# A change to a kernel

A Trainium2 kernel in raw Bass. Each change is traced through the code before it is run; then its result is given, and at the end why.

## The inputs

From the reference program:

~~~python
kernel_name = 'mk_gnn_resnorm_d4_gnn_r64_8df693'
~~~

The reference program's inputs, by name, type and shape:

~~~text
x: float32 [100000, 64]
src: int32 [25000]
dst: int32 [25000]
edge_attr_16: float32 [25000, 16]
edge_weight: float32 [25000]
L0_gnn_W1: float32 [64, 80]
L0_gnn_W2: float32 [64, 64]
L0_gnn_attn: float32 [128]
L0_gnn_bias: float32 [64]
L1_gnn_W_phys: float32 [64, 64]
L1_gnn_W_neur: float32 [64, 64]
L1_gnn_att_w: float32 [128]
L1_gnn_channel_fusion: float32 []
L1_gnn_mlp_w1: float32 [128, 64]
L1_gnn_mlp_b1: float32 [128]
L1_gnn_mlp_w2: float32 [64, 128]
L1_gnn_mlp_b2: float32 [64]
L1_gnn_ln1_g: float32 [64]
L1_gnn_ln1_b: float32 [64]
L1_gnn_ln2_g: float32 [64]
L1_gnn_ln2_b: float32 [64]
L2_gnn_W: float32 [64, 64]
L2_gnn_b: float32 [64]
~~~

## The kernel

This version passes the check below. Parts that the changes do not touch are left out, as marked.

~~~python
import concourse.bass as bass
from concourse import mybir
from contextlib import ExitStack
fp32 = mybir.dt.float32
i32 = mybir.dt.int32
ALU = mybir.AluOpType
ACT = mybir.ActivationFunctionType
AX = mybir.AxisListType
def gnn_resnorm_kernel(nc, x, src, dst, edge_attr, edge_weight, W1, W2, attn, bias0, W_phys, W_neur, att_w,
                       fusion, mlp_w1, mlp_b1, mlp_w2, mlp_b2, ln1_g, ln1_b, ln2_g, ln2_b, L2_W, L2_b, out):
    N, D = x.shape
    E, DE = edge_attr.shape
    HID = mlp_w1.shape[0]
    P = 125
    TC = E // P
    GC = 8
    NG = TC // GC
# ... lines 18 to 20 left out
    GE = GC * P
    NB = 1024
    NBLK = -(-N // NB)
    RW = 136
# ... lines 25 to 27 left out
    SKIP = float(1 << 22)
    FLAT = 1 << 15
    MAGIC = float(3 << 22)
    HALF = N // 2
# ... lines 32 to 41 left out
    x0tab, x2tab, x2none, x3tab = (dram(n, (r, D)) for n, r in (("x0tab", E + 1), ("x2tab", E), ("x2none", E), ("x3tab", E)))
    stab = dram("stab", (E, RW))
    carried = [dram(f"carried{l}", (2, TC, w * D)) for l, w in enumerate((1, 2, 1, 1))]
    ctx = ExitStack()
    with ctx:
        def sb(name, shape, dt=fp32):
            return ctx.enter_context(nc.sbuf_tensor(name, shape, dt))
        names = {}
        def S(name):
            if name not in names:
                names[name] = ctx.enter_context(nc.semaphore(name))
            return names[name]
        u = sb("u", [128, TC * RW])
        xs = u[:, 0:TC * D].rearrange("p (t d) -> p t d", d=D)
        xd = u[:, TC * D:2 * TC * D].rearrange("p (t d) -> p t d", d=D)
        rr = u[:, :].rearrange("p (t w) -> p t w", w=RW)
        rdst, rsrc, rmisc = rr[:, :, 0:D], rr[:, :, D:2 * D], rr[:, :, 2 * D:RW]
# ... lines 59 to 61 left out
        tail = u[:, 2 * TC * D:TC * RW]
        wk = sb("wk", [128, 2 * GE + 2 * GC * 2 * D + 2 * GC * RW])
        sr = [wk[:, GE * j:GE * j + GE] for j in range(2)]
        msg = [wk[:, 2 * GE + 1024 * j:2 * GE + 1024 * j + 1024] for j in range(2)]
        rec = [wk[:, 2 * GE + 2048 + GC * RW * j:2 * GE + 2048 + GC * RW * (j + 1)] for j in range(2)]
        w_ = [wk[:, 512 * j:512 * j + 512] for j in range(12)]
        LANES = range(NL)
        b_x1, b_h, b_s = ([sb(f"{n}{l}", [128, 512]) for l in LANES] for n in ("b_x1", "b_h", "b_s"))
        b_gl = [sb(f"b_gl{l}", [128, 1024]) for l in LANES]
        e_a, e_b, e_c, e_d, q_a, q_b = (sb(n, [128, 512]) for n in ("e_a", "e_b", "e_c", "e_d", "q_a", "q_b"))
        ring = [e_b, e_c, e_d]
        ea_t = [q_a[:, 0:128], q_a[:, 128:256]]
        br_ = [0]
        def in_tail(cols):
            br_[0] += cols
            return tail[0:QB, br_[0] - cols:br_[0]]
        def br3(a):
            return a.rearrange("q (h p) -> q h p", h=2)
        same_in, next_in, pen_in, penn_in, head, tailf = (in_tail(2 * P) for _ in range(6))
        head_pen, tail_pen, lastf, sc_b, m1, m2 = (
            sb(n, [QB, 2 * P])[:, :] for n in ("head_pen", "tail_pen", "lastf", "sc_b", "m1", "m2"))
        ew_b = rec[1][0:QB, 0:2 * P]
        vb = sb("vb", [QB, 2, 128])
        fl4 = sb("fl4", [QB, 4, 2])
        ends = sb("ends", [128, 4])
        ends_i = sb("ends_i", [128, 4])
        carry_b = sb("carry_b", [QB, 2])
# ... lines 89 to 95 stand in the diff
            "score", "ew", "disd", "spos_f", "fidx_f", "hd_s", "tl_s"))
        diss = score
        alpha = sb("alpha", [P, 2, TC])
        hw = sb("hw", [128, TC, 4])
        hwf = hw[:, :, :].rearrange("p t k -> p (t k)")
        ones, rowbuf_i = hwf[:, 0:128], hwf[0:1, 128:640]
        w_e = sb("w_e", [128, Q, 128])
        wef = w_e[0:1, :, :].rearrange("p q c -> p (q c)")
        prow, rowbuf = wef[:, 0:2 * TC].rearrange("p (f c) -> p f c", f=2), hwf[0:1, 0:TC + 1]
        sdot, vsum, rs_c = (sb(n, [P, 2, GC]) for n in ("sdot", "vsum", "rs_c"))
        r5c = sb("r5c", [P, TC])
        r6c = r5c
        ident, blk_j, blk_c = (sb(n, [128, 128]) for n in ("ident", "blk_j", "blk_c"))
        wt = sb("wt", [128, 5, 128])
        W2R, W1X, L2R, W1T, DG2 = range(5)
        sgn = tail[:, 1500:1516]
        wpn = sb("wpn", [128, D])
        w2c = sb("w2c", [128, D])
        att = sb("att", [128, 2, 2])
        vec = sb("vec", [128, 20])
        B0, G1, LB1, G2, LB2, MB2, MB1, L2B, FUS, EPSV, EPS2, CB0, CR, CT, C2, HB1, FUN = range(17)
        rowc = sb("rowc", [128, 4, D])
        R_ATT0, R_ATT1, R_B0, R_C2 = range(4)
        neg2 = sb("neg2", [1, 2])
        ps = ctx.enter_context(nc.psum_tensor("ps", [128, 8 * 512], fp32))
# ... lines 121 to 123 left out
        e0, e1 = bank(6), bank(7)
# ... lines 125 to 147 left out
        def unit(key, rank, text, after=(), **deps):
# ... lines 149 to 403 left out
        def gathered(phase, g):
            n = NG * phase + g
            return S(f"gathered{n % 2}"), 128 * (n // 2 + 1)
        def ringed(n):
            return S(f"ringed{n % 3}"), 128 * (n // 3 + 1)
        steps = [0]
        def stepped(ins):
            steps[0] += 1
            ins.then_inc(S("dve_step"), 1)
            return steps[0]
        def settled(dve):
            dve.wait_ge(S("dve_step"), steps[0])
# ... lines 416 to 552 left out
        def dense_row(n):
            return min(n * NB, N - NB)
# ... lines 555 to 569 left out
        def src_pe(pe, l, m, t, g):
# ... lines 571 to 575 left out
            for q in range(Q):
                last_t = nc.tensor.transpose(pB[l][:, P * q:P * q + P], xs[0:P, GC * g + 2 * q:GC * g + 2 * q + 2, :],
# ... lines 578 to 630 left out
        def dst_pe(pe, l, m, t, g):
# ... lines 632 to 636 left out
            for q in range(Q):
                last_t = nc.tensor.transpose(pB[l][:, P * q:P * q + P], xd[0:P, GC * g + 2 * q:GC * g + 2 * q + 2, :],
# ... lines 639 to 690 left out
        def dst_dve(dve, l, m, t, g):
# ... lines 692 to 696 left out
            nc.vector.tensor_tensor(mv[:, :, 0, :], xs[0:P, GC * g:GC * g + GC, :], bc(grp(alpha[:, 0, :], g), D), ALU.mult)
            nc.vector.tensor_tensor(mv[:, :, 1, :], xs[0:P, GC * g:GC * g + GC, :], bc(grp(alpha[:, 1, :], g), D), ALU.mult)
# ... lines 699 to 706 left out
            r = rec[g % 2][0:P, :].rearrange("p (c w) -> p c w", w=RW)
            if g >= 2:
                dve.wait_ge(S(f"placed{g % 2}"), 128 * (g // 2))
                dve.wait_ge(S("x2_st"), 32 * (g - 1))
            else:
                nc.vector.memset(r[:, :, 2 * D + 4:RW], 0.0)
            for j, a in enumerate((ew, disd, spos_f, fidx_f)):
# ... lines 714 to 716 left out
        def dst_sp(sp, l, m, t, g):
            yield max(t["x"], at["src", g]["out"] + 5, at["u4", g - 2]["t"] + 14.5 if g >= 2 else 0)
            r = rec[g % 2][0:P, :].rearrange("p (c w) -> p c w", w=RW)
            if g >= 2:
                sp.wait_ge(S(f"placed{g % 2}"), 128 * (g // 2))
# ... lines 722 to 728 left out
            in_two(sp, table3(x2tab, g), r[:, :, 0:D], S("x2_st"))
# ... lines 730 to 751 left out
        def sum_pe(pe, n, t):
            pe.wait_ge(S("made"), n + 1)
            pe.wait_ge(S(f"edges_in{n % 2}"), 32 * (n // 2 + 1))
            pe.wait_ge(S("e0_free"), use("e0", t))
# ... lines 756 to 762 left out
        def main_pe(pe, n, t):
# ... lines 764 to 767 left out
            pe.wait_ge(S("e0_free"), use("e0", t["sum"]) + 1)
# ... lines 769 to 776 left out
        def main_act(act, n, t):
# ... lines 778 to 782 left out
            nc.scalar.activation(e_a[:, 0:EW], e0[:, 0:EW], ACT.Identity).then_inc(S("e0_free"), 1)
        def l0_pe(pe, t, g):
            yield t["xt"]
            pe.wait_ge(*gathered(0, g))
            pe.wait_ge(S("e0_free"), use("e0", t["xt"]))
            for q in range(Q):
                last_t = nc.tensor.transpose(e0[:, P * q:P * q + P], xs[0:P, GC * g + 2 * q:GC * g + 2 * q + 2, :], ident[0:P, 0:P])
# ... lines 790 to 792 left out
            pe.wait_ge(S("e0_free"), use("e0", t["et"]))
            nc.tensor.transpose(e0[:, 0:P], ea_t[g % 2][0:P, :], ident[0:P, 0:P]).then_inc(S("l0_et"), 1)
            yield t["f"]
            pe.wait_ge(S("e0_free"), use("e0", t["et"]) + 1)
# ... lines 797 to 805 left out
            pe.wait_ge(S("e0_free"), use("e0", t["s"]))
# ... lines 807 to 809 left out
        def l0_act(act, t, g):
# ... lines 811 to 814 left out
            nc.scalar.activation(e_a[:, 0:EW], e0[:, 0:EW], ACT.Identity).then_inc(S("e0_free"), 1)
            yield t["ec"]
            act.wait_ge(S("l0_et"), g + 1)
            nc.scalar.activation(e_b[:, 0:P], e0[:, 0:P], ACT.Identity).then_inc(S("e0_free"), 1)
# ... lines 819 to 823 left out
        def l0_dve(dve, t, g):
# ... lines 825 to 832 left out
            nc.vector.tensor_copy(grp(score, g), e0[0:P, 0:GC]).then_inc(S("e0_free"), 1)
# ... lines 834 to 841 left out
        def dot_row(dve, a, scratch, r, g):
            k = stepped(nc.vector.tensor_tensor(t3(scratch[0:P, :]), a, row8(r), ALU.mult))
            dve.wait_ge(S("dve_step"), k)
            dotted[0] = stepped(nc.vector.tensor_reduce(grp(r5c, g), t3(scratch[0:P, :]), AX.X, ALU.add))
        dotted = [0]
        def l0d_dve(dve, t, g):
            yield t["a"]
            dve.wait_ge(*gathered(1, g))
            a = xd[0:P, GC * g:GC * g + GC, :]
            dve.wait_ge(S("dve_step"), dotted[0])
            k = stepped(nc.vector.scalar_tensor_tensor(t3(q_b[0:P, :]), a, 0.01, a, ALU.mult, ALU.max))
            yield t["b"]
            dve.wait_ge(S("dve_step"), k)
            dot_row(dve, t3(q_b[0:P, :]), q_b, R_ATT0, g)
        def main0_dve(dve, n, t):
            g = n
            yield t["msg"]
            message(dve, n, xs, alpha[:, 1, :], g)
# ... lines 860 to 869 left out
            a = xd[0:P, GC * g:GC * g + GC, :]
            nc.vector.tensor_tensor(a, a, t3(a0[0:P, :]), ALU.add).then_inc(S("xd_sum"), 1)
        def main0_sp(sp, n, t):
            yield t["out"] + 1
            sp.wait_ge(S("e1_free"), use("e1", t["rows"]) + 1)
            in_two(sp, table(x0tab, n), (e_b, e_c)[n % 2][0:P, :], S(f"x0_st{n % 2}"))
# ... lines 876 to 879 left out
        def xd1_dve(dve, t, g):
            a = xd[0:P, GC * g:GC * g + GC, :]
# ... lines 882 to 893 left out
        def xd1_act(act, t, g):
            yield t["sq"]
            act.wait_ge(S("dst_centred"), 2 * g + 2)
            nc.scalar.activation(q_b[0:P, :], xd[0:P, GC * g:GC * g + GC, :].rearrange("p c d -> p (c d)"),
# ... lines 898 to 902 left out
        def x1s_dve(dve, t, g):
            a = xs[0:P, GC * g:GC * g + GC, :]
            yield t["add"]
            dve.wait_ge(*ringed(g))
            nc.vector.tensor_tensor(a, a, t3(ring[g % 3][0:P, :]), ALU.add).then_inc(S("xs_sum"), 1)
# ... lines 908 to 916 left out
        def x1s_act(act, t, g):
# ... lines 918 to 921 left out
            nc.scalar.activation(q_a[0:P, :], xs[0:P, GC * g:GC * g + GC, :].rearrange("p c d -> p (c d)"),
# ... lines 923 to 927 left out
        def prep_pe(pe, t, k, vc):
            yield t["pa"]
            pe.wait_ge(S("flags"), 2 * k + 1)
            pe.wait_ge(S("e0_free"), use("e0", t["pa"]))
# ... lines 932 to 936 left out
            pe.wait_ge(S("e0_free"), use("e0", t["pb"]))
# ... lines 938 to 941 left out
                    last_f = nc.tensor.matmul(o, fl4[:, f, h:h + 1].broadcast_to((QB, D)), ident[0:QB, 0:QB], start=True, stop=True)
            last_f.then_inc(S("prep_ps"), 1)
        def prep_dve(dve, t, k, vc):
            step = [0]
            def own(ins):
                step[0] = stepped(ins)
            def ready():
                dve.wait_ge(S("dve_step"), step[0])
            yield t["a"]
            dve.wait_ge(S("lists_in"), 48 * (k + 1))
            nc.vector.tensor_copy(vb[:, :, P:P + 1], vb[:, :, 0:1])
            nc.vector.tensor_copy(vb[:, :, P + 1:P + 2], vb[:, :, P - 1:P]).then_inc(S("flags"), 1)
            own(nc.vector.tensor_tensor(br3(m1), vb[:, :, 0:P], br3(m1), ALU.is_equal))
            own(nc.vector.tensor_tensor(br3(m2), vb[:, :, 0:P], br3(m2), ALU.is_equal))
            yield t["b"]
            dve.wait_ge(S("flags"), 2 * k + 1)
            own(nc.vector.tensor_tensor(fl4[:, CW, :], vb[:, :, P], vb[:, :, P + 1], ALU.is_equal))
            ready()
            nc.vector.tensor_copy(fl4[:, CONT, :], br3(m1)[:, :, 0])
            nc.vector.tensor_copy(fl4[:, CONTN, :], br3(m2)[:, :, P - 1])
            nc.vector.tensor_tensor(fl4[:, CWN, :], fl4[:, CW, :], br3(m2)[:, :, P - 1], ALU.mult)
            nc.vector.tensor_tensor(fl4[:, CW, :], fl4[:, CW, :], br3(m1)[:, :, 0], ALU.mult).then_inc(S("flags"), 1)
            yield t["h"]
            own(nc.vector.tensor_tensor(br3(head), vb[:, :, 0:P], vb[:, :, P:P + 1].broadcast_to((QB, 2, P)), ALU.is_equal))
            own(nc.vector.tensor_tensor(br3(tailf), vb[:, :, 0:P], vb[:, :, P + 1:P + 2].broadcast_to((QB, 2, P)), ALU.is_equal))
# ... lines 967 to 973 stand in the diff
            if k == 0:
                nc.vector.tensor_scalar(lastf, m2, -1.0, 1.0, ALU.mult, ALU.add)
                nc.vector.tensor_scalar(head_pen, head, 1.0, -NEG, ALU.subtract, ALU.mult)
                nc.vector.tensor_scalar(tail_pen, tailf, 1.0, -NEG, ALU.subtract, ALU.mult)
                nc.vector.tensor_copy(same_in, m1)
                own(nc.vector.tensor_copy(next_in, m2))
                ready()
                nc.vector.memset(br3(same_in)[:, :, 0:1], 0.0)
                own(nc.vector.memset(br3(next_in)[:, :, P - 1:P], 0.0))
                ready()
                nc.vector.tensor_scalar(pen_in, same_in, 1.0, -NEG, ALU.subtract, ALU.mult)
                nc.vector.tensor_scalar(penn_in, next_in, 1.0, -NEG, ALU.subtract, ALU.mult)
                dve.wait_ge(S("flags"), 2)
                own(nc.vector.tensor_scalar(pcont[:, 0, :], fl4[:, CONT, :], 1.0, -NEG, ALU.subtract, ALU.mult))
                own(nc.vector.tensor_scalar(pcont[:, 1, :], fl4[:, CONTN, :], 1.0, -NEG, ALU.subtract, ALU.mult))
            yield t["f"]
            dve.wait_ge(S("prep_ps"), 2 * k + 2)
            nc.vector.tensor_copy(rflags[:, 0:2, :].rearrange("d f c -> d (f c)"), e0[0:D, 0:2 * TC]).then_inc(S("e0_free"), 1)
            nc.vector.tensor_copy(rflags[:, 2:4, :].rearrange("d f c -> d (f c)"), e1[0:D, 0:2 * TC]).then_inc(S("e1_free"), 1)
        def lists_sp(sp, t, k, lst):
            yield t
            sp.wait_ge(S("list_st"), 32 * (k + 1))
            if k:
                sp.wait_ge(S("carry_fb"), 2)
                sp.wait_ge(S("prep2_done"), 1)
            for o, a in ((1, vb[:, :, 0:P]), (0, br3(m1)), (2, br3(m2))):
                sp.dma_start(a, lst[o:o + E].rearrange("(h q p) -> q h p", h=2, q=QB)).then_inc(S("lists_in"), 16)
# ... lines 1001 to 1019 left out
        def softmax_pe(pe, t, m):
            yield t["t"]
            pe.wait_ge(S("scored"), m + 1)
            pe.wait_ge(S("e0_free"), use("e0", t["t"]))
# ... lines 1024 to 1028 left out
            for j, (step, arrays) in enumerate((("wt", (m1, m2)),) if m == 0 else (("wt", (m1, m2)), ("wt2", (m1, m2)))):
# ... lines 1030 to 1032 left out
                if j == 0:
                    pe.wait_ge(S("e0_free"), use("e0", t[step]))
# ... lines 1035 to 1045 left out
        def softmax_dve(dve, t, m):
            step = [0]
            def own(ins):
                step[0] = stepped(ins)
                dve.wait_ge(S("dve_step"), step[0])
# ... lines 1051 to 1071 left out
            nc.vector.tensor_copy(sc_b, e0[0:QB, 0:2 * P]).then_inc(S("e0_free"), 1)
            yield t["max"]
            dve.wait_ge(S("e0_free"), use("e0", t["t"]) + 1)
# ... lines 1075 to 1083 left out
            for h in range(2):
                ins = nc.vector.scalar_tensor_tensor(br3(m1)[:, h, :], br3(head_pen)[:, h, :] if m == 0 else br3(head_pen)[:, h, :],
# ... lines 1086 to 1096 left out
            for h in range(2):
                ins = nc.vector.scalar_tensor_tensor(br3(m2)[:, h, :], br3(tail_pen)[:, h, :], carry_b[:, h:h + 1],
# ... lines 1099 to 1112 left out
            for h in range(2):
                ins = nc.vector.scalar_tensor_tensor(br3(m1)[:, h, :], br3(head)[:, h, :], carry_b[:, h:h + 1], br3(m1)[:, h, :],
# ... lines 1115 to 1126 left out
            for h in range(2):
                ins = nc.vector.scalar_tensor_tensor(br3(m1)[:, h, :], br3(tailf)[:, h, :], carry_b[:, h:h + 1], br3(m1)[:, h, :],
# ... lines 1129 to 1142 left out
            nc.vector.tensor_copy(alpha[:, 1, :], e0[0:P, 0:TC]).then_inc(S("e0_free"), 1)
# ... lines 1144 to 1153 left out
        def ends_pe(pe, t, layer):
            a, k = (xs, xs, rdst, rdst)[layer], (2, 4, 2, 2)[layer]
# ... lines 1156 to 1158 left out
            if layer < 3:
                yield t["b0"]
                pe.wait_ge(S("weights"), layer + 1)
                pe.wait_ge(S("e0_free"), use("e0", t["b0"]))
# ... lines 1163 to 1169 left out
            else:
                for g in GROUPS:
                    yield t[f"b{g}"]
                    if g == 0:
                        pe.wait_ge(S("weights"), layer + 1)
                        pe.wait_ge(S("e0_free"), use("e0", t["b0"]))
                    pe.wait_ge(*gathered(3, g))
# ... lines 1177 to 1179 left out
        def carry_tiles(layer):
            return (e_b, e_c, e_d) if layer == 0 else (rec[0][:, 0:512], rec[1][:, 0:512], rec[0][:, 512:1024])
# ... lines 1182 to 1193 left out
        def carry_dve(dve, t, layer):
# ... lines 1195 to 1204 left out
            for w in range(nw):
# ... lines 1206 to 1209 left out
                for n, (i, j) in enumerate(halves):
# ... lines 1211 to 1213 left out
                    dve.wait_ge(S("dve_step"), stepped(ins))
                for n, (i, j) in reversed(list(enumerate(halves))):
                    src_h = part(2 * w)[0][:, n, :] if k == 4 else part(0)[0]
                    start = 0.0 if n == len(halves) - 1 else q_b[0:D, o + j:o + j + 1]
                    ins = nc.vector.tensor_tensor_scan(q_b[0:D, o + i:o + j][:, ::-1], rflags[:, CWN, i:j][:, ::-1], src_h[:, ::-1], start,
                                                       ALU.mult, ALU.add)
                    dve.wait_ge(S("dve_step"), stepped(ins))
                nc.vector.tensor_tensor(f_[0:D, TC * w:TC * w + TC], q_a[0:D, o:o + TC], rflags[:, CONT, :], ALU.mult)
                ins = nc.vector.tensor_tensor(b_[0:D, TC * w:TC * w + TC], q_b[0:D, o + 1:o + 1 + TC], rflags[:, CONTN, :], ALU.mult)
            ins.then_inc(S("carry_fb"), 1)
            nc.vector.nop().then_inc(S("e0_free"), 1)
            if layer == 1:
                nc.vector.nop().then_inc(S("e1_free"), 1)
            yield t["copy"]
            dve.wait_ge(S("carry_ps"), layer + 1)
            nc.vector.tensor_copy(rows_[0:QB, 0:4 * nw * D], e1[0:QB, 0:4 * nw * D]).then_inc(S("e1_free"), 1)
        def carry_sp(sp, t, layer):
            nw = 2 if layer == 1 else 1
            rows_ = carry_tiles(layer)[2]
            yield t["copy"] + 1
            sp.wait_ge(S("e1_free"), use("e1", t["t"]) + 1)
            for f in range(2):
                sp.dma_start(carried[layer][f].rearrange("(h q) c -> q h c", h=2),
                             rows_[0:QB, 2 * nw * D * f:2 * nw * D * (f + 1)].rearrange("q (h c) -> q h c", h=2)).then_inc(
                    S("carried_st"), 16)
        def l2w_dve(dve, t):
            yield t["t"]
# ... lines 1241 to 1248 stand in the diff
        def l3w_dve(dve, t):
            yield t["t"]
            dve.wait_ge(S("ends_ps"), 3)
            nc.vector.tensor_tensor(hw[0:P, :, 0], rmisc[0:P, :, 0], hd_s[:, :], ALU.mult)
            nc.vector.tensor_tensor(hw[0:P, :, 1], rmisc[0:P, :, 0], tl_s[:, :], ALU.mult).then_inc(S("weights"), 1)
        def rload_sp(sp, t, g):
            yield t["t"]
            if g == 0:
                for j in range(2):
                    sp.wait_ge(S(f"placed{j}"), 128 * ((NG + 1 - j) // 2))
                sp.wait_ge(S("summed"), 2 * NG)
                sp.wait_ge(S("prep2_done"), 2)
            in_two(sp, rr[0:P, GC * g:GC * g + GC, :].rearrange("p k w -> p (k w)"), table(stab, g), S(f"r_in{g // 5}"))
        def main2_dve(dve, n, t):
            g = n - 2 * NG
            yield t["msg"]
            message(dve, n, rdst, disd, g)
            yield t["same"]
            same_of(dve, n, vcs, g)
            a = rdst[0:P, GC * g:GC * g + GC, :]
            yield t["cen"]
            nc.vector.tensor_tensor(a, a, row8(R_C2), ALU.add).then_inc(S("dst_centred"), 1)
            yield t["var"]
            dve.wait_ge(S("dst_sq"), NG + g + 1)
# ... lines 1273 to 1275 left out
            k = stepped(nc.vector.reciprocal(sdot[:, 0, :], rs_c[:, 0, :]))
            nc.vector.tensor_tensor(a, a, bc(rs_c[:, 0, :], D), ALU.mult).then_inc(S("x3_none"), 1)
            dve.wait_ge(S("dve_step"), k)
# ... lines 1279 to 1281 left out
            dve.wait_ge(*gathered(2, g))
            uu = t3((q_a, q_b)[g % 2][0:P, :])
            nc.vector.tensor_tensor(uu, t3(e1[0:P, :]), rsrc[0:P, GC * g:GC * g + GC, :], ALU.add).then_inc(S("e1_free"), 1)
# ... lines 1285 to 1288 left out
            nc.vector.tensor_reduce(vsum[:, 1, :], t3(ring[g % 2][0:P, :]), AX.X, ALU.add).then_inc(S("src_var"), 1)
            yield t["fin"]
            dve.wait_ge(S("src_rstd"), NG + g + 1)
            nc.vector.tensor_tensor(rsrc[0:P, GC * g:GC * g + GC, :], uu, bc(rs_c[:, 1, :], D), ALU.mult).then_inc(S("x3_src"), 1)
        def main2_act(act, n, t):
# ... lines 1294 to 1298 left out
            nc.scalar.activation(t3(e_d[0:P, :]), rdst[0:P, GC * g:GC * g + GC, :], ACT.Square).then_inc(S("dst_sq"), 1)
# ... lines 1300 to 1308 left out
            nc.scalar.activation(ring[g % 2][0:P, :], (q_a, q_b)[g % 2][0:P, :], ACT.Square).then_inc(S("src_sq"), 1)
# ... lines 1310 to 1313 left out
        def main2_sp(sp, n, t):
# ... lines 1315 to 1317 left out
            in_two(sp, table3(x3tab, g), rsrc[0:P, GC * g:GC * g + GC, :], S("x3_st"))
        def only_dve(dve, t, g):
            yield t["t"]
            dve.wait_ge(*gathered(3, g))
            dve.wait_ge(S("x3_none"), g + 1)
            dve.wait_ge(*ringed(NG + g - 3))
            nc.vector.tensor_tensor(t3(ring[(NG + g) % 3][0:P, :]), rdst[0:P, GC * g:GC * g + GC, :], bc(grp(r6c, g), D),
                                    ALU.mult).then_inc(S("final_rows"), 1)
        def main3_dve(dve, n, t):
# ... lines 1327 to 1329 left out
            message(dve, n, rdst, rmisc[0:P, :, 0], g)
# ... lines 1331 to 1335 left out
            nc.vector.tensor_tensor(uu, t3(e1[0:P, :]), rsrc[0:P, GC * g:GC * g + GC, :], ALU.add).then_inc(S("e1_free"), 1)
            yield t["v"]
            dve.wait_ge(S("src_sq"), NG + slot + 1)
            nc.vector.tensor_reduce(vsum[:, 1, :], t3(ring[(NG + slot) % 3][0:P, :]), AX.X, ALU.add).then_inc(S("src_var"), 1)
            yield t["fin"]
            dve.wait_ge(S("src_rstd"), NG + slot + 1)
            nc.vector.tensor_tensor(t3(ring[(NG + slot) % 3][0:P, :]), uu, bc(rs_c[:, 1, :], D), ALU.mult).then_inc(S("final_rows"), 1)
        def main3_act(act, n, t):
# ... lines 1344 to 1347 left out
            act.wait_ge(*ringed(NG + slot - 3))
            nc.scalar.activation(ring[(NG + slot) % 3][0:P, :], (q_a, q_b)[g % 2][0:P, :], ACT.Square).then_inc(S("src_sq"), 1)
# ... lines 1350 to 1354 left out
        sfl, dfl, eio = w_[0][:, 0:256], w_[1][:, 0:256], w_[9][:, 0:256].bitcast(i32)
# ... lines 1356 to 1373 left out
        def index_pe(pe):
            yield from ix_hop_pe(pe, IX["h1"], 0, JOIN[2 % 2])
            yield from ix_hop_pe(pe, IX["h2"], 1, JOIN[(2 + 8) % 2])
            for k, name in enumerate(("cb", "la", "fb", "nb", "eb")):
                yield from hop_rows_pe(pe, IX[name] + 3, IX[name] + 5, k, "ix", 128, 4)
# ... lines 1379 to 1382 left out
        def index_sp(sp):
            yield 1
            sp.wait_ge(S("cleared"), 1)
            full = E // 256
            sp.dma_start(sfl.bitcast(i32)[0:full, :], src[0:full * 256].rearrange("(p f) -> p f", f=256)).then_inc(S("ix_in"), 16)
            sp.dma_start(sfl.bitcast(i32)[full:full + 1, 0:E - full * 256], src[full * 256:E].rearrange("(o f) -> o f", o=1)).then_inc(
                S("ix_in"), 16)
            d = dfl.bitcast(i32)
            over = E - FLAT // 2
# ... lines 1392 to 1395 left out
            sp.dma_start(d[rows_:rows_ + 1, 128:128 + over - rows_ * 128],
                         dst[FLAT // 2 + rows_ * 128:E].rearrange("(o f) -> o f", o=1)).then_inc(S("ix_in"), 16)
            sp.dma_start(sc_b.bitcast(i32).rearrange("q (h p) -> q h p", h=2), src.rearrange("(h q p) -> q h p", h=2, q=QB)).then_inc(
# ... lines 1399 to 1438 left out
        def index_dve(dve):
# ... lines 1440 to 1447 left out
            def own(ins):
                step[0] = stepped(ins)
            def ready():
                dve.wait_ge(S("dve_step"), step[0])
# ... lines 1452 to 1522 left out
            def undo_stage(a, b, j, m, done=None):
                lo, hi = (v.bitcast(i32) for v in pairs(a, j))
                blo, bhi = (v.bitcast(i32) for v in pairs(b, j))
                t = w_[6][:, 0:256].rearrange("p (b j) -> p b j", j=j).bitcast(i32)
                mk = masks[:, m, :].rearrange("p (b j) -> p b j", j=j).bitcast(i32)
# ... lines 1528 to 1554 left out
            ki, gi = w_[6][:, 0:256].bitcast(i32), w_[7][:, 0:256].bitcast(i32)
            sf = w_[8][:, 0:256]
            key = srt[0].bitcast(i32)
            cp(sf, sfl.bitcast(i32))
# ... lines 1559 to 1568 left out
            bits = s1.bitcast(i32)
            ei, ki, gi = (w_[j][:, 0:256].bitcast(i32) for j in (5, 6, 7))
# ... lines 1571 to 1593 left out
            ts(a[:, 0:256], dfl.bitcast(i32), 2.0, None, ALU.mult)
# ... lines 1595 to 1647 left out
            k_i = X["t"].bitcast(i32)
# ... lines 1649 to 1703 left out
            stt(addr, addr, -float(E), valid, ALU.add, ALU.mult)
            ts(addr, addr, float(E), None, ALU.add)
            yield tick(1.2)
            wi, di = t.bitcast(i32), t2.bitcast(i32)
# ... lines 1708 to 1712 left out
            ts(a.bitcast(i32), wi, 1 << 30, None, ALU.bitwise_or)
# ... lines 1714 to 1738 left out
            W = b.bitcast(i32)
            yield until("out")
            wi = w_[6].bitcast(i32)
# ... lines 1742 to 1744 left out
            ts(w_[7].bitcast(i32), W, 15, FLAT - 1, ALU.logical_shift_right, ALU.bitwise_and)
            cp(w_[1], w_[7].bitcast(i32))
# ... lines 1747 to 1749 left out
            ei = w_[8][:, 0:256].bitcast(i32)
            ts(ei, X["es"][:, 0:256], float(KEY2), None, ALU.add)
            yield tick(0.6)
            k2 = pair[0].bitcast(i32)
            ts(w_[3][:, 0:256].bitcast(i32), W[:, 256:512], FLAT - 1, None, ALU.bitwise_and)
            stt(k2[:, 0:256], ei, 15, w_[3][:, 0:256].bitcast(i32), ALU.logical_shift_left, ALU.bitwise_or)
            yield tick(0.6)
            yield from address(w_[3], X["io"], w_[9], w_[2], 256)
            cp(w_[2][:, 0:256].bitcast(i32), w_[3][:, 0:256])
            yield tick(0.6)
            stt(k2[:, 256:512], ei, 15, w_[2][:, 0:256].bitcast(i32), ALU.logical_shift_left, ALU.bitwise_or)
# ... lines 1761 to 1763 left out
            ts(w_[8].bitcast(i32), s2.bitcast(i32), FLAT - 1, None, ALU.bitwise_and)
            cp(w_[4], w_[8].bitcast(i32))
# ... lines 1766 to 1768 left out
        def prep2_sp(sp, t, k):
# ... lines 1770 to 1777 left out
            for o, a in loads:
                sp.dma_start(br3(o), a[0:E].rearrange("(h q p) -> q h p", h=2, q=QB)).then_inc(S("prep2_in"), 16)
        def prep2_act(act, t, k):
            yield t["rs"]
            act.wait_ge(S("prep2_deg"), k + 1)
            a = q_b[0:QB, 0:2 * P] if k == 0 else q_a[0:QB, 2 * P:4 * P]
            nc.scalar.activation(a, a, ACT.Abs_reciprocal_sqrt).then_inc(S("prep2_rs"), 1)
        def prep2_dve(dve, t, k):
            step = [0]
            def own(ins):
                step[0] = stepped(ins)
                dve.wait_ge(S("dve_step"), step[0])
            deg, rs, fin = (q_a[0:QB, 0:2 * P], q_b[0:QB, 0:2 * P], q_a[0:QB, 2 * P:4 * P]) if k == 0 else (None, None, q_b[0:QB, 0:2 * P])
            yield t["a"]
            dve.wait_ge(S("prep2_in"), (64, 96)[k])
            if k == 0:
                nc.vector.tensor_scalar(rs, deg, 1.0, None, ALU.max).then_inc(S("prep2_deg"), 1)
                own(nc.vector.scalar_tensor_tensor(fin, deg, 0.0, lastf, ALU.is_equal, ALU.mult))
                own(nc.vector.scalar_tensor_tensor(br3(fin), br3(fin), -SKIP, vb[:, :, 0:P], ALU.mult, ALU.add))
                own(nc.vector.tensor_scalar(fin, fin, SKIP, None, ALU.add))
                yield t["b"]
                dve.wait_ge(S("prep2_rs"), 1)
                own(nc.vector.scalar_tensor_tensor(rs, deg, 0.0, rs, ALU.is_gt, ALU.mult))
            else:
                nc.vector.nop().then_inc(S("prep2_deg"), 1)
                own(nc.vector.scalar_tensor_tensor(br3(fin), br3(m2), SKIP, vb[:, :, 0:P], ALU.mult, ALU.add))
                yield t["b"]
                dve.wait_ge(S("prep2_rs"), 2)
            nc.vector.nop().then_inc(S("prep2_made"), 1)
# ... lines 1807 to 1824 stand in the diff
            arrays = (((m1, m2), (q_b[0:QB, 0:2 * P], sc_b)), ((q_a[0:QB, 0:2 * P], q_a[0:QB, 2 * P:4 * P]), (head, tailf)))[k]
            yield t["p"]
            pe.wait_ge(S("prep2_made"), k + 1)
            pe.wait_ge(S("e0_free"), use("e0", t["p"]))
            pe.wait_ge(S("e1_free"), use("e1", t["p"]))
            for o, both in ((e0, arrays[0]), (e1, arrays[1])):
                for i, a in enumerate(both):
                    for h in range(2):
                        last_t = nc.tensor.transpose(o[0:P, TC * i + QB * h:TC * i + QB * h + QB], br3(a)[:, h, :], ident[0:QB, 0:QB])
            last_t.then_inc(S("prep2_ps"), 1)
            yield t["q"]
            pe.wait_ge(S("e0_free"), use("e0", t["q"]))
            for h in range(2):
                last_t = nc.tensor.transpose(e0[0:P, QB * h:QB * h + QB], br3(fin)[:, h, :], ident[0:QB, 0:QB])
            last_t.then_inc(S("prep2_ps"), 1)
        def srcix_pe(pe):
            yield T_SRC_IX + 1
            pe.wait_ge(S("src_f"), 1)
            pe.wait_ge(S("pool_c"), 2)
            for i, a in enumerate((q_a[0:QB, 0:2 * P], q_b[0:QB, 0:2 * P])):
                for h in range(2):
                    last_t = nc.tensor.transpose(e1[0:P, TC * i + QB * h:TC * i + QB * h + QB], br3(a)[:, h, :], ident[0:QB, 0:QB])
            last_t.then_inc(S("src_ps"), 1)
        def srcix_dve(dve):
            yield T_SRC_IX
            dve.wait_ge(S("src_in"), 32)
# ... lines 1851 to 1857 stand in the diff
        def edges_time(n):
            def summed_at(k):
                return at["dst", k - NG]["a"] if NG <= k < 2 * NG else at["main", k]["sum"]
            return max(summed_at(n - 2) + 2.6 if n >= 2 else 0, at["lay", n // NG]["copy"] + 1.8)
        EDGES = [(n, edges_time(n)) for n in range(4 * NG)]
        LISTS = ((0, T_PREP - 8), (1, at["lay", 1]["scan"] + 4.8))
        def lanes(eng, dense, src_, dst_):
            return [dict(dense=dense, src=src_, dst=dst_)[kind](eng, l, m, t, n)
                    for l in LANES for m, (t, kind, n) in enumerate(lane_jobs[l])]
        VECS = ((B0, bias0), (G1, ln1_g), (LB1, ln1_b), (G2, ln2_g), (LB2, ln2_b), (MB2, mlp_b2), (L2B, L2_b))
        wbd = b_gl[0][:, 0:3 * 128].rearrange("p (w c) -> p w c", w=3)
        w1d, w2s, w1e_s, w1e_t, zpn = (b_gl[1][:, a:b] for a, b in ((0, 128), (128, 256), (256, 256 + DE), (384, 384 + D), (512, 640)))
        LOADED = 16 * (2 * 7 + 2 + 2 * 3 + 2 + 4 + 1 + 1 + 2 + 3)
        pio, gio, bio = (w_[7][:, 16 * j:16 * j + 16].bitcast(i32) for j in range(3))
        def setup_loads(act):
            act.wait_ge(S("cleared"), 1)
            n = 0
            def get(o, a):
                nonlocal n
                act.dma_start(o, a).then_inc(S("loaded"), 16)
                n += 16
            for m, a in ((0, W2), (1, W1[:, 0:D]), (2, L2_W)):
                for h in range(2):
                    get(wbd[64 * h:64 * h + 64, m, 64 * h:64 * h + 64], a)
            for h in range(2):
# ... lines 1883 to 1940 left out
        def setup_sp(sp):
# ... lines 1942 to 1948 left out
            sp.dma_start(x0tab[E:E + 1, :], rowc[0:1, R_B0, :]).then_inc(S("x0_none"), 16)
        def signs_dve(dve):
            step = [0]
            def own(ins):
                step[0] = stepped(ins)
                dve.wait_ge(S("dve_step"), step[0])
# ... lines 1955 to 1963 left out
            nc.vector.tensor_copy(w_[4][:, 0:256], dfl.bitcast(i32)).then_inc(S("dlist_made"), 1)
        @block.sync
        def _(sp):
# ... lines 1967 to 1976 left out
            for k in range(3):
                sp.wait_ge(*ringed(3 * NG - 1 - k))
            for l in LANES:
                sp.wait_ge(S(f"rows_st{l}"), 16 * before(l, len(lane_jobs[l]), dense=1, src=1))
        @block.gpsimd
        def _(pool):
            nc.gpsimd.memset(ident[:, :], 1.0).then_inc(S("pool_c"), 1)
            pool.wait_ge(S("pool_c"), 1)
            nc.gpsimd.affine_select(out=ident[:, :], in_=ident[:, :], pattern=[[-1, 128]], compare_op=ALU.is_equal, fill=0.0,
                                    base=0, channel_multiplier=1).then_inc(S("pool_c"), 1)
            nc.gpsimd.iota(pio, pattern=[[0, 16]], base=0, channel_multiplier=1).then_inc(S("pool_c"), 1)
            nc.gpsimd.iota(eio, pattern=[[1, 256]], base=0, channel_multiplier=256).then_inc(S("pool_c"), 1)
            nc.gpsimd.iota(f3(ix_tile["io"]), pattern=[[FLAT // 2, 4], [1, 128]], base=0, channel_multiplier=128,
                           allow_small_or_imprecise_dtypes=True).then_inc(S("pool_c"), 1)
            def at(ap):
                return bass.IndirectOffsetOnAxis(ap=ap, axis=0)
            def gather(o, tab, ix, s, rows_n=None):
                kw = {} if rows_n is None else dict(bounds_check=rows_n - 1, oob_is_err=False)
                pool.indirect_dma_start(out=o, out_offset=None, in_=tab, in_offset=at(ix), **kw).then_inc(s, 16)
            def scatter(tab, rows_n, ix, a, s):
                pool.indirect_dma_start(out=tab, out_offset=at(ix), in_=a, in_offset=None, bounds_check=rows_n - 1,
                                        oob_is_err=False).then_inc(s, 16)
            pool.wait_ge(S("src_ready"), 1)
            pool.sem_inc(S("pool_turn"))
            for g in GROUPS:
                if g >= 2:
# ... lines 2003 to 2009 stand in the diff
                if g == FIRST_MASKED:
                    pool.wait_ge(S("masks_free"), 1)
# ... lines 2012 to 2018 stand in the diff
            pool.wait_ge(S("xd_sum"), NG)
            pool.wait_ge(S("prep2_done"), 1)
            pool.sem_inc(S("pool_turn"))
            for g in GROUPS:
                if g >= 3:
                    pool.wait_ge(*ringed(g - 3))
# ... lines 2025 to 2045 stand in the diff
            for g in GROUPS:
# ... lines 2047 to 2053 stand in the diff
                pool.wait_ge(S("final_rows"), n + 1)
                pool.sem_inc(S("pool_turn"))
# ... lines 2056 to 2062 stand in the diff
            pe_programs += [prep_pe(pe, at["prep", k], k, (vcd, vcs)[k]) for k in range(2)]
            pe_programs += lanes(pe, dense_pe, src_pe, dst_pe)
            pe_programs += [l0_pe(pe, at["l0", g], g) for g in GROUPS]
            pe_programs += [softmax_pe(pe, at["sm", m], m) for m in range(2)]
            pe_programs += [ends_pe(pe, at["lay", layer], layer) for layer in range(4)]
            pe_programs += [carry_pe(pe, at["lay", layer], layer) for layer in range(4)]
            pe_programs += [prep2_pe(pe, at["prep2", k], k) for k in range(2)]
            pe_programs += [main_pe(pe, n, t0) for part in MAIN for n, t0 in part]
            play(*pe_programs)
        @block.scalar
        def _(act):
            setup_loads(act)
            act_programs = [setup_act(act)] + lanes(act, dense_act, src_act, dst_act)
            act_programs += [l0_act(act, at["l0", g], g) for g in GROUPS]
            act_programs += [softmax_act(act, at["sm", m], m) for m in range(2)]
            act_programs += [prep2_act(act, at["prep2", k], k) for k in range(2)]
            act_programs += [main_act(act, n, t0) for part in MAIN for n, t0 in part]
            act_programs += [xd1_act(act, at["xd1", g], g) for g in GROUPS] + [x1s_act(act, at["x1s", g], g) for g in GROUPS]
            act_programs += [main2_act(act, n, t0) for n, t0 in MAIN[1]] + [main3_act(act, n, t0) for n, t0 in MAIN[2]]
            play(*act_programs)
        @block.vector
        def _(dve):
            nc.vector.memset(sfl.bitcast(i32), -1)
            nc.vector.memset(dfl.bitcast(i32), N)
            nc.vector.memset(wbd, 0.0)
            nc.vector.memset(att[:, :, :], 0.0)
# ... lines 2089 to 2094 stand in the diff
            nc.vector.memset(col(EPS2), EPS * EPS)
            nc.vector.memset(blk_j[:, :], 0.0)
            dve.wait_ge(S("dve_step"), stepped(dve.drain()))
            nc.vector.memset(blk_j[0:64, 0:64], 1.0 / D)
            nc.vector.memset(blk_j[64:128, 64:128], 1.0 / D)
            dve.wait_ge(S("dve_step"), stepped(dve.drain()))
            dve.wait_ge(S("pool_c"), 2)
            nc.vector.tensor_tensor(blk_c[:, :], ident[:, :], blk_j[:, :], ALU.subtract).then_inc(S("consts"), 1)
            dve_programs = [srcix_dve(dve), signs_dve(dve), setup_dve(dve), index_dve(dve)]
            dve_programs += [prep_dve(dve, at["prep", k], k, (vcd, vcs)[k]) for k in range(2)]
            dve_programs += lanes(dve, dense_dve, src_dve, dst_dve)
            dve_programs += [l0_dve(dve, at["l0", g], g) for g in GROUPS] + [l0d_dve(dve, at["l0d", g], g) for g in GROUPS]
            dve_programs += [softmax_dve(dve, at["sm", m], m) for m in range(2)]
            dve_programs += [carry_dve(dve, at["lay", layer], layer) for layer in range(4)]
            dve_programs += [prep2_dve(dve, at["prep2", k], k) for k in range(2)]
            dve_programs += [main0_dve(dve, n, t0) for n, t0 in MAIN[0]]
            dve_programs += [xd1_dve(dve, at["xd1", g], g) for g in GROUPS] + [x1s_dve(dve, at["x1s", g], g) for g in GROUPS]
            dve_programs += [l2w_dve(dve, at["l2w", 0]), l3w_dve(dve, at["l3w", 0])]
            dve_programs += [main2_dve(dve, n, t0) for n, t0 in MAIN[1]] + [only_dve(dve, at["only", g], g) for g in GROUPS]
            dve_programs += [main3_dve(dve, n, t0) for n, t0 in MAIN[2]]
            play(*dve_programs)
_INS = ['x', 'src', 'dst', 'edge_attr_16', 'edge_weight', 'L0_gnn_W1', 'L0_gnn_W2', 'L0_gnn_attn', 'L0_gnn_bias',
        'L1_gnn_W_phys', 'L1_gnn_W_neur', 'L1_gnn_att_w', 'L1_gnn_channel_fusion', 'L1_gnn_mlp_w1', 'L1_gnn_mlp_b1',
        'L1_gnn_mlp_w2', 'L1_gnn_mlp_b2', 'L1_gnn_ln1_g', 'L1_gnn_ln1_b', 'L1_gnn_ln2_g', 'L1_gnn_ln2_b', 'L2_gnn_W',
        'L2_gnn_b']
# ... lines 2120 to 2137 left out
~~~

## The check

Each version is built for the chip and then run in the instruction-level simulator with its race detector on. The run must end, and the outputs must be finite and agree with the reference within bounds. A version can fail by a data race, a semaphore race, a deadlock, NaN or inf, wrong values, a read of memory that it has not written, or a refusal by the build. The simulator fills memory that was never written with NaN and refuses most reads of bytes that still belong to an earlier tile.

## Change 1, to the kernel above

~~~diff
--- before.py
+++ after.py
@@ -89,7 +89,7 @@
         pcont = sb("pcont", [QB, 2, 2])
         rflags = sb("rflags", [D, 4, TC])
         CW, CONT, CWN, CONTN = range(4)
-        src_i, dst_i, dpos_i, rank_i, sfin_i = (sb(n, [P, TC], i32) for n in ("src_i", "dst_i", "dpos_i", "rank_i", "sfin_i"))
+        src_i, dst_i, dpos_i, rank_i, sfin_i = (sb(n, [128, TC], i32) for n in ("src_i", "dst_i", "dpos_i", "rank_i", "sfin_i"))
         spos_i, fidx_i, dps_i = src_i, dst_i, dpos_i
         vcd, vcs = (sb(n, [128, TC]) for n in ("vcd", "vcs"))
         score, ew, disd, spos_f, fidx_f, hd_s, tl_s = (sb(n, [P, TC]) for n in (
@@ -967,7 +967,7 @@
             yield t["pc"]
             dve.wait_ge(S("prep_ps"), 2 * k + 1)
             if k == 0:
-                nc.vector.tensor_copy(dst_i[:, :], e0[0:P, 0:TC]).then_inc(S("dst_ready"), 1)
+                nc.vector.tensor_copy(dst_i[0:P, :], e0[0:P, 0:TC]).then_inc(S("dst_ready"), 1)
             nc.vector.tensor_copy(vc[0:P + 2, :], e0[0:P + 2, 0:TC]).then_inc(S("e0_free"), 1)
             yield t["c"]
             ready()
@@ -1241,8 +1241,9 @@
             for j in range(5):
                 dve.wait_ge(S(f"r_in{j}"), 160)
             dve.wait_ge(S("prep2_done"), 2)
-            nc.vector.tensor_copy(spos_i[:, :], rmisc[0:P, :, 2])
-            nc.vector.tensor_copy(fidx_i[:, :], rmisc[0:P, :, 3]).then_inc(S("s_index"), 1)
+            dve.wait_ge(S("dve_step"), stepped(nc.vector.memset(fidx_i[96:128, :], int(SKIP))))
+            nc.vector.tensor_copy(spos_i[0:P, :], rmisc[0:P, :, 2])
+            nc.vector.tensor_copy(fidx_i[0:P, :], rmisc[0:P, :, 3]).then_inc(S("s_index"), 1)
             dve.wait_ge(S("dve_step"), stepped(nc.vector.tensor_tensor(disd[:, :], diss[:, :], rmisc[0:P, :, 1], ALU.mult)))
             nc.vector.tensor_tensor(hw[0:P, :, 0], disd[:, :], hd_s[:, :], ALU.mult)
             nc.vector.tensor_tensor(hw[0:P, :, 1], disd[:, :], tl_s[:, :], ALU.mult).then_inc(S("weights"), 1)
@@ -1807,18 +1808,18 @@
             yield t["c"]
             dve.wait_ge(S("prep2_ps"), 2 * k + 1)
             if k == 0:
-                nc.vector.tensor_copy(dpos_i[:, :], e0[0:P, 0:TC])
-                nc.vector.tensor_copy(rank_i[:, :], e0[0:P, TC:2 * TC]).then_inc(S("e0_free"), 1)
+                nc.vector.tensor_copy(dpos_i[0:P, :], e0[0:P, 0:TC])
+                nc.vector.tensor_copy(rank_i[0:P, :], e0[0:P, TC:2 * TC]).then_inc(S("e0_free"), 1)
                 nc.vector.tensor_copy(disd[:, :], e1[0:P, 0:TC])
                 nc.vector.tensor_copy(spos_f[:, :], e1[0:P, TC:2 * TC]).then_inc(S("e1_free"), 1)
             else:
-                nc.vector.tensor_copy(dps_i[:, :], e0[0:P, 0:TC])
+                nc.vector.tensor_copy(dps_i[0:P, :], e0[0:P, 0:TC])
                 nc.vector.tensor_copy(diss[:, :], e0[0:P, TC:2 * TC]).then_inc(S("e0_free"), 1)
                 nc.vector.tensor_copy(hd_s[:, :], e1[0:P, 0:TC])
                 nc.vector.tensor_copy(tl_s[:, :], e1[0:P, TC:2 * TC]).then_inc(S("e1_free"), 1)
             yield t["d"]
             dve.wait_ge(S("prep2_ps"), 2 * k + 2)
-            nc.vector.tensor_copy((fidx_f, sfin_i)[k][:, :], e0[0:P, 0:TC]).then_inc(S("e0_free"), 1)
+            nc.vector.tensor_copy((fidx_f, sfin_i)[k][0:P, :], e0[0:P, 0:TC]).then_inc(S("e0_free"), 1)
             dve.drain().then_inc(S("prep2_done"), 1)
         def prep2_pe(pe, t, k):
             fin = (q_a[0:QB, 2 * P:4 * P], q_b[0:QB, 0:2 * P])[k]
@@ -1851,7 +1852,7 @@
             nc.vector.tensor_copy(q_a[0:QB, 0:2 * P], sc_b.bitcast(i32)).then_inc(S("src_f"), 1)
             yield T_SRC_IX + 2
             dve.wait_ge(S("src_ps"), 1)
-            nc.vector.tensor_copy(src_i[:, :], e1[0:P, 0:TC]).then_inc(S("src_ready"), 1)
+            nc.vector.tensor_copy(src_i[0:P, :], e1[0:P, 0:TC]).then_inc(S("src_ready"), 1)
             nc.vector.tensor_copy(ew[:, :], e1[0:P, TC:2 * TC]).then_inc(S("e1_free"), 1)
         MAIN = ([(g, at["main", g]) for g in GROUPS], [(n, at["main", n]) for n in range(2 * NG, 3 * NG)],
                 [(n, at["main", n]) for n in range(3 * NG, 4 * NG)])
@@ -2003,7 +2004,7 @@
                     pool.wait_ge(*gathered(0, g - 2))
                     pool.sem_inc(S("pool_turn"))
                 for b in range(GC * g, GC * g + GC):
-                    gather(xs[0:P, b, :], x, src_i[:, b:b + 1], gathered(0, g)[0])
+                    gather(xs[:, b, :], x, src_i[:, b:b + 1], gathered(0, g)[0])
             pool.wait_ge(S("dst_ready"), 1)
             pool.sem_inc(S("pool_turn"))
             for g in GROUPS:
@@ -2012,7 +2013,7 @@
                 pool.wait_ge(*gathered(1, g - 2))
                 pool.sem_inc(S("pool_turn"))
                 for b in range(GC * g, GC * g + GC):
-                    gather(xd[0:P, b, :], x, dst_i[:, b:b + 1], gathered(1, g)[0])
+                    gather(xd[:, b, :], x, dst_i[:, b:b + 1], gathered(1, g)[0])
             for k in range(2):
                 pool.wait_ge(S(f"x0_st{k}"), 32 * ((NG + 1 - k) // 2))
             pool.wait_ge(S("x0_none"), 16)
@@ -2025,21 +2026,21 @@
                     pool.wait_ge(S("xs_sum"), g - 2)
                     pool.sem_inc(S("pool_turn"))
                 for k in range(GC):
-                    gather(ring[g % 3][0:P, D * k:D * k + D], x0tab, dpos_i[:, GC * g + k:GC * g + k + 1], ringed(g)[0])
+                    gather(ring[g % 3][:, D * k:D * k + D], x0tab, dpos_i[:, GC * g + k:GC * g + k + 1], ringed(g)[0])
             for g in GROUPS:
                 l, m, _ = place["dst", g]
                 pool.wait_ge(S(f"rows_out{l}"), m + 1)
                 pool.wait_ge(S(f"none_in{g % 2}"), 32 * (g // 2 + 1))
                 pool.sem_inc(S("pool_turn"))
                 for k in range(GC):
-                    scatter(stab, E, rank_i[:, GC * g + k:GC * g + k + 1], rec[g % 2][0:P, RW * k:RW * k + RW], S(f"placed{g % 2}"))
+                    scatter(stab, E, rank_i[:, GC * g + k:GC * g + k + 1], rec[g % 2][:, RW * k:RW * k + RW], S(f"placed{g % 2}"))
             pool.wait_ge(S("x2_st"), 32 * NG)
             for g in GROUPS:
                 pool.wait_ge(S(f"r_in{g // 5}"), 160)
                 pool.wait_ge(*gathered(2, g - 2))
                 pool.sem_inc(S("pool_turn"))
                 for b in range(GC * g, GC * g + GC):
-                    gather(rsrc[0:P, b, :], x2tab, dps_i[:, b:b + 1], gathered(2, g)[0], E)
+                    gather(rsrc[:, b, :], x2tab, dps_i[:, b:b + 1], gathered(2, g)[0], E)
             pool.wait_ge(S("x3_st"), 32 * NG)
             pool.wait_ge(S("x3_none"), NG)
             pool.wait_ge(S("s_index"), 1)
@@ -2047,7 +2048,7 @@
                 pool.wait_ge(*gathered(3, g - 2))
                 pool.sem_inc(S("pool_turn"))
                 for b in range(GC * g, GC * g + GC):
-                    gather(rdst[0:P, b, :], x3tab, spos_i[:, b:b + 1], gathered(3, g)[0], E)
+                    gather(rdst[:, b, :], x3tab, spos_i[:, b:b + 1], gathered(3, g)[0], E)
             for l in LANES:
                 pool.wait_ge(S(f"rows_st{l}"), 16 * before(l, len(lane_jobs[l]), dense=1, src=1))
             for n in range(2 * NG):
@@ -2056,7 +2057,7 @@
                 ix = (fidx_i, sfin_i)[n // NG]
                 for k in range(GC):
                     b = GC * (n % NG) + k
-                    scatter(out, N, ix[:, b:b + 1], ring[(NG + n) % 3][0:P, D * k:D * k + D], ringed(NG + n)[0])
+                    scatter(out, N, ix[:, b:b + 1], ring[(NG + n) % 3][:, D * k:D * k + D], ringed(NG + n)[0])
         @block.tensor
         def _(pe):
             pe_programs = [srcix_pe(pe), setup_pe(pe), index_pe(pe)]
@@ -2089,6 +2090,10 @@
             nc.vector.memset(neg2[:, 0:1], -5.0)
             nc.vector.memset(neg2[:, 1:2], -7.0)
             nc.vector.memset(w_e[:, :, :], 0.0)
+            for a in (src_i, dst_i, dpos_i):
+                nc.vector.memset(a[96:128, :], 0)
+            for a in (rank_i, sfin_i):
+                nc.vector.memset(a[96:128, :], int(SKIP))
             dve.drain().then_inc(S("cleared"), 1)
             nc.vector.memset(ones, 1.0)
             nc.vector.memset(col(EPSV), EPS)
~~~

### Trace

1. Hunks in order:
 - Five index tiles `src_i, dst_i, dpos_i, rank_i, sfin_i` grow from `[P, TC]` to `[128, TC]`; the aliases `spos_i, fidx_i, dps_i` follow.
 - `dst_i` is written as `[0:P]` in `prep_dve`.
 - `l2w_dve` gains a memset of `fidx_i[96:128]` to `int(SKIP)` with a `dve_step` wait; its two copies become `[0:P]`.
 - The copies in `prep2_dve` and `srcix_dve` become `[0:P]`.
 - Pool gathers into `xs`, `xd`, `ring`, `rsrc` and `rdst` take 128 partitions.
 - Scatters from `rec` to `stab` and from `ring` to `out` take 128 partitions.
 - The vector block memsets rows 96 to 127 of the five tiles before `cleared`.

2. Sizes. DVE waits `r_in{j}` for five j at 160, with 32 per `in_two`, so five groups each: NG = 25, TC = 200, E = 25000. RW = 136 = 2D + 8 with D = 64, and GE = 1000. A tile of 125 partitions and one of 128 take the same bytes per partition, so space does not grow.

3. Legality of the new memsets. Start partition 96, 32 rows, i32, SBUF, on VectorE. The passing code already memsets an i32 view (`nc.vector.memset(sfl.bitcast(i32), -1)`). `int(SKIP)` = 4194304 is exact in fp32. This closes.

4. Do the pad memsets overwrite real indices in rows 96 to 124? They precede `dve.drain().then_inc(S("cleared"), 1)`, and later `dve.wait_ge(S("dve_step"), stepped(dve.drain()))` holds DVE until they are done, before the programs play. The copies to `[0:P]` come after. In `l2w_dve` the memset is waited on through `dve_step` before the `fidx_i[0:P]` copy, which then rewrites 96 to 124. Rows 125 to 127 keep SKIP. Ordered.

5. Does an alias spoil the pad? `src_i`/`spos_i` pad 0: used for `x`, then for `x3tab` row 0. `dpos_i`/`dps_i` pad 0: `x0tab` row 0, then `x2tab` row 0. `dst_i` pad 0 for `x`, then SKIP as `fidx_i`, set before `s_index`, which Pool waits on. `rank_i` and `sfin_i` hold SKIP throughout. Every alias has the pad its use needs.

6. Could the `fidx_i` memset overtake phase 1 gathers still reading `dst_i`? Pool waits `xd_sum` at NG, which DVE raises after its own `gathered(1, g)` waits, and `l2w_dve` follows all five `r_in` waits, long after. The old copy into rows 0 to 124 had the same order. Closed by `dve.wait_ge(*gathered(1, g))` in `l0d_dve`.

7. Are the gathered pad rows written in the tables? `x0tab` row 0 is stored by `main0_sp`, and Pool waits both `x0_st{k}`. `x2tab` waits for `x2_st` at 32·NG and `x3tab` for `x3_st` at 32·NG. All rows are finite. Closed.

8. Gather destinations. `u` has 128 partitions, so rows 125 to 127 exist. Does `sgn = tail[:, 1500:1516]` collide? It occupies u columns 27100 to 27115; `xs`/`xd` stop at 25600. In the `rr` view, t = 199 starts at 27064 and its `rdst` runs to 27127, covering `sgn`. That gather is phase 3, and `rload_sp` already overwrote those columns for rows 0 to 124 much earlier, so `sgn` is dead by then. The masks region has the existing `masks_free` wait. The lines defining the masks are left out. Phase 2 and 3 writes over old phase 0 and 1 pad rows come after consumers waited on those semaphores. No new race appears in printed lines.

9. Semaphore counts. Eight gathers per group at 16 give 128, matching `128 * (n // 2 + 1)`; ring and `placed` counts also stay. The partition count does not alter the increment: the Trainium skill's DMA page says that on SWDGE all 16 engines post their +1 whatever the shape.

10. `out` scatter source. `ring[j][:, D*k:D*k+D]`, rows 125 to 127. The x0 gathers now fill all 128 rows of all 512 columns of `e_b, e_c, e_d` (25 groups over three slots), finite values. Later `final_rows` writers touch `[0:P]` only. The pads are initialised; SKIP against `bounds_check=N-1` drops them.

11. `stab` scatter source. `rec[g % 2][:, RW*k:RW*k+RW]` now reads rows 125 to 127 as well. Who writes those? `dst_dve` and `dst_sp` build through `rec[g % 2][0:P, :]`, and even the column memset `nc.vector.memset(r[:, :, 2 * D + 4:RW], 0.0)` is on that 125-row view. So only older tenants of `wk` can have written the pad rows.

12. The addresses: `wk` has 2·1000 + 2048 + 2·1088 = 6224 columns. `rec[0]` is 4048 to 5135, `rec[1]` 5136 to 6223. The index tiles `w_[j]` with 12 of 512 columns cover 0 to 6143 on 128 partitions. Columns 6144 to 6223 have no `w_` tile. They are `rec[1]` columns 1008 to 1087, inside the k = 7 record (952 to 1087).

13. Other names for those columns: `sr` and `msg` end at 4048; `carry_tiles` use `rec[1][:, 0:512]`; `ew_b` uses `rec[1][0:QB, 0:250]`. None reaches columns 1008 onward on rows 125 to 127. The initial vector memsets cover `sfl`, `dfl`, `wbd`, `att`, `neg2`, `w_e`, constants, `blk_j` and the index pads, none of them `rec`. Lines of `setup_*` and `index_*` are left out, but the declared `w_` views end at 6143.

14. First trips: g = 0 scatters from `rec[0]`, all under `w_[7]` to `w_[10]`, possibly written by indexing. g = 1, k = 7 scatters `rec[1][:, 952:1088]`: rows 125, 126, 127, columns 1008 to 1087 hold unwritten NaN. Their index is SKIP, so `bounds_check=E-1` drops the destination write and `stab` stays clean. The source operand still names those bytes. Whether the simulator examines source rows whose index is dropped is not shown; if it checks the whole `in_` operand, the run stops there. The same happens for g = 3, 5 and so on.

15. Could SKIP overflow in the `stab` address? 4194304·544 bytes is 2281701376, above 2^31, while `out` at 256 bytes per row stays under. With the bound compared first it does not matter; the order is not shown, and the Trainium skill does not say.

16. Weighing. Index pads, counts, aliases and ordering close. The open fault is the k = 7 scatter from `rec[1]` in odd groups reading pad bytes that no printed line writes. Values cannot be corrupted if dropped rows are truly ignored, so a pass remains possible. The forecast is that the unwritten source read is met first, at g = 1.

Verdict before the run: it reads memory that it has not written, or goes out of bounds (chance of passing: 45 in 100).

### Result

The version read memory that it had not written, or went out of bounds.

~~~text
RuntimeError: Attempt to read data for sbuf tensor wk (id: 7) accessed memory that's partially uninitialized
~~~

## Trying a fix

Steps 12 to 14 found this: tensor wk in the message contains rec[1], whose columns 1008 to 1087 lie past the last w_ view. The widened stab scatter reads rows 125 to 127 there, so the source check likely precedes the SKIP drop.

~~~diff
--- before.py
+++ after.py
@@ -2091,4 +2091,5 @@
             nc.vector.memset(neg2[:, 1:2], -7.0)
             nc.vector.memset(w_e[:, :, :], 0.0)
+            nc.vector.memset(rec[1][96:128, 1008:GC * RW], 0.0)
             for a in (src_i, dst_i, dpos_i):
                 nc.vector.memset(a[96:128, :], 0)
~~~

The memset writes wk columns 6144 to 6223 on rows 96 to 127 before the drain that raises cleared, so real records overwrite rows 96 to 124 later. It avoids the w_ columns that Pool's iotas fill without waiting. No count or space changes. The remaining risk is that left-out index lines leave part of w_[7] to w_[11] unwritten on the pad rows, or that SKIP times the 544-byte stab row overflows. Chance of passing: 72 in 100.

The patched version passed the check.

The run confirms that giving `rec[1]` columns 1008 to 1087 a value on the pad rows removes the refusal, and that no second fault of the checked kinds follows; it does not show at which `g` the read was met, and the patched version was not run on a chip. The patch gives the unwritten bytes a value and gives up no part of the change. The index of rows 125 to 127 is SKIP, above `bounds_check=E-1`, so neither the old bytes nor the zeros are meant to reach `stab`: the patch changes no result and only quiets the check. Limiting this scatter's source and index to `[0:P]` would take back one widened line.

## Why change 1 failed

The rule that decides the case comes from the message and the passing run together: the simulator wants every source byte of an indirect scatter written, also in rows whose index is out of bounds and which are dropped.

Before the change, `[0:P]` kept the pad rows out of this read. If a chip compares the bound first, it discards those rows and only the checker objects.

The trace in hindsight. Steps 11 to 14 decided it, and their recount holds.

Step 14 left open whether the simulator examines source rows whose index is dropped; the runs indicate that it does. The patched version gives the other `wk` pad columns no new write and passes, so other code fills those that the scatter reads, as step 14 guessed of indexing; the lines that do so are largely left out. Step 15's doubt about the size of 4194304·544 stays in the patched version, which passes; a simulator run does not settle it for a chip. Steps 8 and 13 rested partly on left-out lines, the mask region and `setup_*`/`index_*`.

To carry over. When a transfer is widened to more partitions, check for every source column who writes the added rows, even where their indices are out of bounds; where a buffer is shared through aliases, compare the rows and columns that each alias covers and that are really written.
